# A change to a kernel

A Trainium2 kernel in Tile. Each change is traced through the code before it is run; then its result is given, and at the end why.

## The inputs

From the reference program:

~~~python
kernel_name = 'mk_seq_postln_d1_jaxref_r4_fa05a4'
~~~

The reference program's inputs, by name, type and shape:

~~~text
L0_attn_x: float32 [8, 1024, 256]
L0_attn_Wq: float32 [256, 256]
L0_attn_bq: float32 [256]
L0_attn_Wk: float32 [256, 256]
L0_attn_bk: float32 [256]
L0_attn_Wv: float32 [256, 256]
L0_attn_bv: float32 [256]
L0_attn_Wo: float32 [256, 256]
L0_attn_bo: float32 [256]
L0_ffn_router_w0: float32 [256, 32]
L0_ffn_wg0: float32 [32, 256, 128]
L0_ffn_wu0: float32 [32, 256, 128]
L0_ffn_wd0: float32 [32, 128, 256]
L0_ffn_router_w1: float32 [256, 32]
L0_ffn_wg1: float32 [32, 256, 128]
L0_ffn_wu1: float32 [32, 256, 128]
L0_ffn_wd1: float32 [32, 128, 256]
~~~

## The kernel

This version passes the check below.

~~~python
from collections import defaultdict
from contextlib import ExitStack, nullcontext
import numpy as np
import concourse.bass as bass
import concourse.tile as tile
from concourse import mybir
from concourse.bass import ds, ts
from concourse.masks import make_identity
from concourse._compat import with_exitstack
F32 = mybir.dt.float32
F32R = mybir.dt.float32r
BF16 = mybir.dt.bfloat16
I32 = mybir.dt.int32
U32 = mybir.dt.uint32
AF = mybir.ActivationFunctionType
ALU = mybir.AluOpType
AX = mybir.AxisListType
P = 128
B, L, D = 8, 1024, 256
H, DH = 16, 16
E, HID, TOPK = 32, 128, 2
NG = H // 4
NTB = L // P
NT = B * NTB
NV = B * 2 * NG
CAP = B * L
BLK = 128
NBLK = B * L * TOPK // BLK + E
EARLY = ((B - 1) * L * TOPK - E * (BLK - 1)) // BLK
NOWHERE = 1 << 22
EPS = 1e-5
SPB = 2 * NG * NTB
NS = B * SPB
LEAD = 4
FIRST = 3
DMA = 4
MAX, LAST, TABLES, TAIL, MAKE, PARTS, SCATTER = range(7)
RATES = {"pe": (0.28, 0.7), "dve": (0.4, 0.8), "act": (0.4, 0.8), "pool": (1.5, 1.5)}
BLOCK_RATES = {"pe": (0.5, 0.7), "dve": (0.8, 0.8), "act": (0.8, 0.8), "pool": (0.56, 0.6)}
PINNED = True
KQ = 96
QPARTS = (0, 1, 2, 0, 1, 0)
KPARTS = (0, 0, 0, 1, 1, 2)
def bc(ap, axis, n):
    ap = ap.unsqueeze(axis)
    shape = list(ap.shape)
    shape[axis] = n
    return ap.to_broadcast(shape)
@with_exitstack
def postln_attn_moe_kernel(ctx: ExitStack, tc: tile.TileContext, x, xt, w, small, bo, wgu0, wd0, wgu1, wd1,
                           rope, out):
    nc = tc.nc
    PSUM = bass.MemoryType.PSUM
    const = ctx.enter_context(tc.tile_pool(name="const", bufs=1))
    dram = ctx.enter_context(tc.tile_pool(name="dram", bufs=1, space=bass.MemoryType.DRAM))
    xs = [dram.tile([E * CAP, D], F32, name=f"xs{g}") for g in range(2)]
    md = [dram.tile([E * CAP, 2], F32, name=f"md{g}") for g in range(2)]
    yk = [dram.tile([2 * B * L + NBLK * BLK, D], F32, name=f"yk{g}") for g in range(2)]
    yd = dram.tile([B * L, D], F32, name="yd")
    qd = [dram.tile([H, 2, 6, DH // 2, L], BF16, name=f"qd{i}") for i in range(2)]
    kd = [dram.tile([H, 2, 6, DH // 2, L], BF16, name=f"kd{i}") for i in range(2)]
    avd = [dram.tile([H, 32, L], F32, name=f"avd{i}") for i in range(2)]
    rzd = [dram.tile([P, 64], F32, name=f"rzd{i}") for i in range(2)]
    xv = x.rearrange("b l d -> (b l) d").rearrange("(t p) d -> p t d", p=P)
    ydv = yd.rearrange("(t p) d -> p t d", p=P)
    order = tc.keep_in_program_order
    def load(dst, src):
        return order(nc.sync.dma_start(dst, src))
    class InOrder:
        pinned = False
        def __init__(self, engine):
            self.engine = engine
        def __getattr__(self, name):
            f = getattr(self.engine, name)
            return lambda *a, **k: order(f(*a, **k)) if InOrder.pinned else f(*a, **k)
    pe, act, dve, gps = (InOrder(e) for e in (nc.tensor, nc.scalar, nc.vector, nc.gpsimd))
    ident = const.tile([P, P], F32, name="ident")
    make_identity(nc, ident)
    epsc = const.tile([P, 1], F32, name="epsc")
    nc.vector.memset(epsc, EPS)
    iota_e = const.tile([P, E], F32, name="iota_e")
    nc.gpsimd.iota(iota_e, pattern=[[1, E]], base=0, channel_multiplier=0,
                   allow_small_or_imprecise_dtypes=True)
    iota_p = const.tile([P, 1], F32, name="iota_p")
    nc.gpsimd.iota(iota_p, pattern=[[1, 1]], base=0, channel_multiplier=1,
                   allow_small_or_imprecise_dtypes=True)
    count = const.tile([P, 2 * E], F32, name="count")
    nc.vector.memset(count, 0.0)
    make, attn, after, rest = (ExitStack() for _ in range(4))
    def pool(stack, name, bufs, side="left", **kw):
        return stack.enter_context(tc.tile_pool(name=name, bufs=bufs, side=side, **kw))
    t2, t4 = pool(rest, "t2", 2, "right"), pool(rest, "t4", 4, "right")
    t1, w4 = pool(after, "t1", 1, "right"), pool(after, "w4", 4, "right")
    a1, a2, a3 = (pool(attn, f"a{i}", i, "right") for i in (1, 2, 3))
    qs, ks, vt, free = [None] * 3, [None] * 3, [None] * 2, {}
    def ring(stack, i):
        r = pool(stack, f"ring{i}", 1, "right")
        qs[i] = r.tile([KQ + 3, 4, 512], BF16, name=f"qs{i}")
        ks[i] = r.tile([KQ + 3, 2, 4, 512], BF16, name=f"ks{i}")
    def values_of(stack, i):
        vt[i] = pool(stack, f"vt{i}", 1, "right").tile([P, NTB, H, DH + 1], F32, name=f"vt{i}")
    ring(attn, (NV - 1) % 3)
    values_of(attn, (B - 1) % 2)
    for step, what, i in ((NS - NTB, ring, (NV - 2) % 3), (NS - 2 * NTB, ring, (NV - 3) % 3),
                          (SPB * (B - 1), values_of, B % 2)):
        free[step] = ExitStack()
        what(free[step], i)
    wpool = pool(make, "wpool", 1)
    cs = wpool.tile([P, 2, L], F32, name="cs")
    wqT, wkT = ([wpool.tile([P, 2, 2, P], F32R, name=f"w{n}T{i}") for i in range(2)] for n in "qk")
    wvT = [wpool.tile([P, 2, D], F32R, name=f"wvT{i}") for i in range(2)]
    bqc = wpool.tile([P, 2], F32, name="bqc")
    bkc = wpool.tile([P, 2], F32, name="bkc")
    zero = wpool.tile([P, D], F32, name="zero")
    nowhere = wpool.tile([P, E, 2], F32, name="nowhere")
    identb = a1.tile([P, P], BF16, name="identb")
    nc.vector.tensor_copy(identb, ident)
    woT = [t1.tile([P, 2, D], F32R, name=f"woT{i}") for i in range(2)]
    wr = t1.tile([P, 2, 2 * E], F32, name="wr")
    bob = t1.tile([P, D], F32, name="bob")
    iota_k = t1.tile([P, 2], F32, name="iota_k")
    nc.gpsimd.iota(iota_k, pattern=[[1, 2]], base=0, channel_multiplier=0,
                   allow_small_or_imprecise_dtypes=True)
    onesb = t1.tile([P, P], BF16, name="onesb")
    nc.vector.memset(onesb, 1.0)
    before = t1.tile([P, P], BF16, name="before")
    nc.gpsimd.memset(before, 1.0)
    nc.gpsimd.affine_select(out=before, in_=before, compare_op=ALU.is_gt, fill=0.0, base=0,
                            pattern=[[1, P]], channel_multiplier=-1)
    iota_t = t1.tile([P, NT], F32, name="iota_t")
    nc.gpsimd.iota(iota_t, pattern=[[2 * P, NT]], base=0, channel_multiplier=2,
                   allow_small_or_imprecise_dtypes=True)
    p1 = pool(after, "p1", 3, space=PSUM)
    p2 = pool(attn, "p2", 2, space=PSUM)
    pa = pool(attn, "pa", 1, space=PSUM)
    w4k = pool(make, "w4k", 2)
    xp = pool(make, "xp", 2)
    rp = pool(make, "rp", 3)
    def ps2(name):
        return p2.tile([P, 2, 512], F32, tag="p2", name=name)
    def bank(name, dt=F32):
        return p1.tile([P, 512], dt, tag="p1", name=name)
    xin = {}
    def load_x(b, half):
        xin[b, half] = w4k.tile([P, 2, 512], F32, tag="xin", name=f"xin{b}_{half}")
        load(xin[b, half], xt[b, half])
    def split(hi, lo, src):
        nc.scalar.copy(hi, src)
        nc.vector.tensor_tensor(lo, src, hi, ALU.subtract)
    av = pa.tile([P, 512], F32, name="av")
    nc.vector.memset(av, 0.0)
    with tc.tile_pool(name="wload", bufs=1) as wl:
        wn = wl.tile([P, 4, 2, D], F32, name="wn")
        nc.scalar.dma_start(wn[:, 0:2], w[:, 0:2])
        for half in range(2):
            load_x(0, half)
        sm = wl.tile([P, 6], F32, name="sm")
        nc.scalar.dma_start(sm, small[:, 0:6])
        load(cs, rope)
        nc.scalar.dma_start(wn[:, 2:4], w[:, 2:4])
        bo1 = wl.tile([P, D], F32, name="bo1")
        load(bo1, bo.partition_broadcast(P))
        load(wr.rearrange("p c e -> p (c e)"), small[:, 6:])
        nc.vector.tensor_copy(bkc, sm[:, 0:2])
        nc.vector.tensor_copy(bqc, sm[:, 2:4])
        bvc = sm[:, 4:6]
        wof = wn[:, 3]
        for n, dst in enumerate((wkT, wqT, wvT, woT)):
            split(*(t if n >= 2 else t.rearrange("p c a m -> p c (a m)") for t in dst), wn[:, n])
        bvr = wl.tile([P, 2, P], F32, name="bvr")
        nc.vector.memset(bvr, 1.0)
        for c in range(2):
            nc.vector.tensor_scalar_mul(bvr[:, c, :], bvr[:, c, :], bvc[:, c : c + 1])
        ps = ps2("psbo")
        for c in range(2):
            nc.tensor.matmul(ps[:, 0, 0:D], bvr[:, c, :], wof[:, c, :], start=(c == 0), stop=(c == 1))
        nc.vector.tensor_tensor(bob, bo1, ps[:, 0, 0:D], ALU.add)
    for i in range(3):
        nc.gpsimd.memset(ks[i][KQ : KQ + 3], 1.0)
    for v in vt:
        nc.gpsimd.memset(v[:, :, :, DH:], 1.0)
    nc.gpsimd.memset(zero, 0.0)
    nc.gpsimd.memset(nowhere[:, :, 0], float(NOWHERE))
    nc.gpsimd.memset(nowhere[:, :, 1], 0.0)
    ptp = pool(make, "ptp", 6)
    def zeros(g, q):
        def first(a):
            return a.rearrange("(e n) d -> n e d", e=E)[0:P]
        load(first(xs[g])[:, ts(q, 8), :], bc(zero, 1, 8))
        if q == 0:
            load(first(md[g]), nowhere)
    xT, raw, pt = {}, {}, {}
    def products(out, lhs, rhs):
        steps = [(i, j, c) for i, j in ((0, 0), (0, 1), (1, 0)) for c in range(2)]
        for i, j, c in steps:
            pe.matmul(out, lhs(i, c), rhs(j, c), start=(i, j, c) == steps[0], stop=(i, j, c) == steps[-1])
    def split_x(b, half, eng):
        x = xin.pop((b, half))
        hi, lo = xT[b, half] = [xp.tile([P, 2, 512], F32R, tag=f"xT{i}", name=f"xT{b}_{half}_{i}") for i in range(2)]
        for c in range(2):
            yield 1, dict(act=0.5)
            act.copy(hi[:, c, :], x[:, c, :])
        for c in range(2):
            yield 1, dict(pool=1.2)
            eng.tensor_tensor(lo[:, c, :], x[:, c, :], hi[:, c, :], ALU.subtract)
    def project_qk(b, op, half):
        r = raw[b, op, half] = rp.tile([P, 2, 512], F32, tag="raw", name=f"raw{b}_{op}_{half}")
        x = xT[b, half]
        w, bias = ((wqT, bqc), (wkT, bkc))[op]
        for a in range(2):
            yield 1, dict(pe=1.28)
            ps = bank(f"psqk{b}_{op}_{half}_{a}")
            products(ps, lambda i, c: w[i][:, c, a, :], lambda j, c: x[j][:, c, :])
            yield 1, dict(act=0.57)
            act.activation(r[:, a, :], ps, AF.Identity, bias=bias[:, a : a + 1])
    def project_v(b, half):
        x = xT[b, half]
        for t in (0, 2):
            yield 1, dict(pe=1.28)
            ps = bank(f"psv{b}_{half}_{t}").rearrange("p (t d) -> p t d", t=2)
            for k in range(2):
                products(ps[:, k, :], lambda i, c: x[i][:, c, ts(t + k, P)], lambda j, c: wvT[j][:, c, :])
            yield 1, dict(act=0.48)
            act.copy(vt[b % 2][:, ds(half * 4 + t, 2), :, 0:DH], ps.rearrange("p t (h i) -> p t h i", h=H))
    def rotate(b, op, half, eng):
        r = raw.pop((b, op, half))
        t = w4k.tile([P, 2, 512], F32, tag="rt", name=f"rt{b}_{op}_{half}")
        h, m, l = pt[b, op, half] = [ptp.tile([P, 2, 512], BF16, tag="pt", name=f"pt{b}_{op}_{half}_{i}")
                                     for i in range(3)]
        cos, sin = (cs[:, i, ts(half, 512)] for i in range(2))
        for dst, by in ((t, sin), (r, cos)):
            for a in range(2):
                yield 0, dict(pool=1.22)
                eng.tensor_tensor(dst[:, a, :], r[:, a, :], by, ALU.mult)
        for a, sign in ((0, ALU.subtract), (1, ALU.add)):
            for dst in (h, r):
                yield 0, dict(pool=1.22)
                eng.tensor_tensor(dst[:, a, :], r[:, a, :], t[:, 1 - a, :], sign)
        for dst, a, b in ((m, r, h), (r, r, h), (l, r, m)):
            yield 0, dict(pool=2.1)
            eng.tensor_tensor(dst, a, b, ALU.subtract)
    def store_parts(b, op, half, heads=range(H)):
        src = pt[b, op, half]
        dst, parts = ((qd, QPARTS), (kd, KPARTS))[op]
        rows = ds(heads.start * 8, len(heads) * 8)
        for i in sorted(range(6), key=lambda i: parts[i]):
            load(dst[b % 2][heads.start : heads.stop, half, i], src[parts[i]][rows].rearrange("p a t -> p (a t)"))
    def unit(v):
        b, i = divmod(v, 2 * NG)
        return b, *divmod(i, NG)
    def load_stack(v, op):
        b, half, g = unit(v)
        src, dst = ((qd, qs[v % 3]), (kd, ks[v % 3]))[op]
        for i in range(2) if op else (half,):
            load(dst[0:KQ, i] if op else dst[0:KQ],
                 src[b % 2][ts(g, 4), i].rearrange("h b i (a t) -> (b i a) h t", a=2))
    negm = {}
    def max_tile(m):
        v, k = divmod(m, 2 * NTB)
        t, j = divmod(k, 4)
        if k == 0:
            negm[v] = a2.tile([P, 4, NTB // 2], F32, tag="negm", name=f"negm{v}")
        ps = ps2(f"psm{v}_{k}")
        for c in range(2):
            pe.matmul(ps[:, c, :], qs[v % 3][0:KQ, j, ts(t, P)],
                      ks[v % 3][0:KQ, c, j, :], start=True, stop=True)
        dve.tensor_reduce(negm[v][:, j, t : t + 1], ps.rearrange("p a n -> p (a n)"), AX.X,
                          ALU.max, negate=True)
    def finish_max(v):
        yield 0, {}
        n = negm.pop(v)
        p = a2.tile([P, 3, 4, NTB // 2], BF16, tag="negp", name=f"negp{v}")
        yield 0, dict(dve=0.1)
        dve.tensor_copy(p[:, 0], n)
        yield 1, dict(dve=0.2)
        dve.tensor_tensor(p[:, 1], n, p[:, 0], ALU.subtract)
        dve.tensor_tensor(n, n, p[:, 0], ALU.subtract)
        yield 1, dict(dve=0.1)
        dve.tensor_tensor(p[:, 2], n, p[:, 1], ALU.subtract)
        yield 1, dict(pe=0.06)
        ps = bank(f"psn{v}", BF16)[0:48, 0:P]
        pe.transpose(ps, p.rearrange("p s j t -> p (s j t)"), identb)
        yield 1, dict(act=0.16)
        nm = a2.tile([48, P], BF16, tag="nm", name=f"nm{v}")
        act.copy(nm, ps)
        act.dma_start(qs[v % 3][KQ : KQ + 3].rearrange("s j (t p) -> s (j t) p", p=P), nm)
    es = {}
    def score(v, c, j):
        if j == 0:
            es[v, c] = a3.tile([P, 4, 512], F32, tag="es", name=f"es{v}_{c}")
        ps = bank(f"pss{v}_{c}_{j}")
        pe.matmul(ps, ks[v % 3][:, c // 4, j, ts(c % 4, P)], qs[v % 3][:, j, :], start=True, stop=True)
        act.activation(es[v, c][:, j, :], ps, AF.Exp, scale=DH ** -0.5)
    def values(v, c):
        b, half, g = unit(v)
        e = es.pop((v, c))
        for j in range(4):
            pe.matmul(av[ds(32 * j, DH + 1), :], vt[b % 2][:, c, 4 * g + j, :], e[:, j, :],
                      start=(c == 0), stop=(c == NTB - 1))
        if c == NTB - 1:
            ev = a2.tile([P, 512], F32, tag="ev", name=f"ev{v}")
            act.copy(ev, av)
            load(avd[b % 2][ts(g, 4), :, ts(half, 512)], ev)
    def layernorm_stats(pool, rows, n, name):
        st = pool.tile([P, n, 6], F32, tag="bst", name=f"bst{name}")
        mv = pool.tile([P, n, 2], F32, tag="mv", name=f"mv{name}")
        for i in range(n):
            nc.vector.bn_stats(st[:, i, :], rows[:, i, :])
            nc.vector.bn_aggr(mv[:, i, :], st[:, i, :])
        nc.scalar.activation(mv[:, :, 1], mv[:, :, 1], AF.Sqrt, bias=epsc)
        nc.vector.reciprocal(mv[:, :, 1], mv[:, :, 1])
        return mv
    NH = NTB // 2
    S = 2 * NH
    def tail(b, half):
        nm = f"{b}_{half}"
        tiles = ds(b * NTB + half * NH, NH)
        def small(pool, shape, tag, dt=F32):
            return pool.tile(shape, dt, tag=tag, name=f"{tag}{nm}")
        yield 0, {}
        src = avd[b % 2][:, :, ts(half, 512)]
        z = small(t1, [P, 64], "z")
        load(z, src[:, DH, :].rearrange("h (t n) -> h t n", n=64))
        w = small(w4, [P, 2, 512], "w4")
        for c in range(2):
            load(w[:, c, :], src[ts(c, 8), 0:DH, :])
        rows = small(t2, [P, NH, D], "rows")
        load(rows, xv[:, tiles, :])
        yield DMA, dict(dve=0.5)
        rz = rzd[half]
        dve.reciprocal(z, z)
        load(rz, z)
        rzb = small(w4, [P, 2, 512], "w4")
        for c in range(2):
            load(rzb[:, c, :], bc(rz.rearrange("(h t) n -> h (t n)", h=H)[ts(c, 8)], 1, DH))
        yield 1, dict(pool=2.4)
        gps.tensor_tensor(rows, rows, bc(bob, 1, NH), ALU.add)
        ab = [small(w4, [P, 2, 512], "w4", F32R) for i in range(2)]
        for c in range(2):
            yield (2 * DMA, 1)[c], dict(dve=0.6)
            dve.tensor_tensor(w[:, c, :], w[:, c, :], rzb[:, c, :], ALU.mult)
        for c in range(2):
            yield 1, dict(act=0.5)
            act.copy(ab[0][:, c, :], w[:, c, :])
        for c in range(2):
            yield 1, dict(dve=0.6)
            dve.tensor_tensor(ab[1][:, c, :], w[:, c, :], ab[0][:, c, :], ALU.subtract)
        st = small(t2, [P, NH, 6], "bst")
        mv = small(t2, [P, NH, 2], "mv")
        for t in (0, 2):
            yield 1, dict(pe=1.28)
            ps = bank(f"pso{nm}_{t}").rearrange("p (t d) -> p t d", t=2)
            for k in range(2):
                products(ps[:, k, :], lambda i, c: ab[i][:, c, ts(t + k, P)], lambda j, c: woT[j][:, c, :])
            yield 1, dict(dve=0.6)
            r = rows[:, t : t + 2, :]
            dve.tensor_tensor(r, ps, r, ALU.add)
        for t in range(NH):
            yield 0, dict(dve=0.34)
            dve.bn_stats(st[:, t, :], rows[:, t, :])
        for t in (0, 2):
            yield 0, dict(dve=0.2)
            for i in (t, t + 1):
                dve.bn_aggr(mv[:, i, :], st[:, i, :])
        mean, var = mv[:, :, 0], mv[:, :, 1]
        v, r, t, nb = (small(t1, [P, NH], f"is{i}") for i in range(4))
        yield 0, dict(dve=0.2)
        dve.tensor_scalar_add(v, var, EPS)
        yield 0, dict(dve=0.3)
        dve.tensor_single_scalar(t.bitcast(I32), v.bitcast(I32), 1, op=ALU.logical_shift_right)
        dve.tensor_scalar(v, v, -0.5, None, op0=ALU.mult)
        yield 0, dict(dve=0.2)
        dve.tensor_scalar(r.bitcast(I32), t.bitcast(I32), -1.0, float(0x5F3759DF), op0=ALU.mult, op1=ALU.add)
        for i in range(3):
            yield 0, dict(dve=0.2)
            dve.tensor_tensor(t, r, r, ALU.mult)
            yield 0, dict(dve=0.2)
            dve.tensor_tensor(t, t, v, ALU.mult)
            yield 0, dict(dve=0.2)
            dve.scalar_tensor_tensor(r, t, 1.5, r, op0=ALU.add, op1=ALU.mult)
        yield 0, dict(dve=0.2)
        dve.scalar_tensor_tensor(nb, mean, -1.0, r, op0=ALU.mult, op1=ALU.mult)
        for t in range(NH):
            yield 1, dict(act=0.4)
            act.activation(rows[:, t, :], rows[:, t, :], AF.Identity, bias=nb[:, t : t + 1], scale=r[:, t : t + 1])
        load(ydv[:, tiles, :], rows)
        yT = small(w4, [P, 2, 512], "w4")
        for ic in range(2):
            yield 1, dict(pe=0.43)
            ps = bank(f"pst{nm}_{ic}")
            for t in range(NH):
                pe.transpose(ps[:, ts(t, P)], rows[:, t, ts(ic, P)], ident)
            yield 1, dict(act=0.48)
            act.copy(yT[:, ic, :], ps)
        lg = small(t1, [P, NH, 2 * E], "lg")
        yield 1, dict(pe=0.86)
        pl = bank(f"psl{nm}")[:, 0 : NH * 2 * E]
        for t in range(NH):
            for ic in range(2):
                pe.matmul(pl[:, ts(t, 2 * E)], yT[:, ic, ts(t, P)], wr[:, ic, :], start=(ic == 0), stop=(ic == 1))
        yield 1, dict(act=0.27)
        act.copy(lg.rearrange("p t e -> p (t e)"), pl)
        lg = lg.rearrange("p t (g e) -> p (t g) e", g=2)
        m = small(t1, [P, S], "rm")
        yield 1, dict(dve=0.34)
        dve.tensor_reduce(m, lg, AX.X, ALU.max)
        yield 0, dict(dve=0.34)
        dve.tensor_tensor(lg, lg, bc(m, 2, E), ALU.subtract)
        yield 1, dict(act=0.31)
        act.activation(lg, lg, AF.Exp)
        yield 1, dict(dve=0.34)
        dve.tensor_reduce(m, lg, AX.X, ALU.add)
        yield 0, dict(dve=0.2)
        dve.reciprocal(m, m)
        yield 0, dict(dve=0.34)
        dve.tensor_tensor(lg, lg, bc(m, 2, E), ALU.mult)
        m8 = small(t1, [P, S, 8], "m8")
        i8 = small(t1, [P, S, 8], "i8", U32)
        for s0 in (0, NH):
            yield 0, dict(dve=0.41)
            for s in range(s0, s0 + NH):
                dve.max(m8[:, s, :], lg[:, s, :])
        for s0 in (0, NH):
            yield 0, dict(dve=0.41)
            for s in range(s0, s0 + NH):
                dve.max_index(i8[:, s, :], m8[:, s, :], lg[:, s, :])
        ix = small(t1, [P, NH, 2, 2], "ix")
        mt = small(t4, [P, NH, 2, 2, 2], "mt")
        yield 1, dict(dve=0.1, pool=0.8)
        dve.tensor_copy(ix, i8[:, :, 0:2].rearrange("p (t g) k -> p t g k", g=2))
        for g in range(2):
            gps.tensor_tensor(mt[:, :, g, :, 0], bc(iota_t[:, tiles], 2, 2), bc(iota_k, 1, NH), ALU.add)
            gps.tensor_scalar_mul(mt[:, :, g, :, 1],
                                        m8[:, :, 0:2].rearrange("p (t g) k -> p t g k", g=2)[:, :, g, :], 0.5)
        oh = small(t1, [P, NH, 2, 2, E], "oh")
        yield 0, dict(dve=0.6)
        dve.tensor_tensor(oh.rearrange("p t g k e -> p (t g k) e"), bc(ix.rearrange("p t g k -> p (t g k)"), 2, E),
                          bc(iota_e, 1, 4 * NH), ALU.is_equal)
        oh = oh.rearrange("p t g k e -> p (t g) k e")
        c = small(t1, [P, NH, 2 * E], "rc", BF16)
        cum = small(t1, [P, NH + 1, 2 * E], "rcum", BF16)
        yield 0, dict(dve=0.4)
        dve.tensor_tensor(c.rearrange("p t (g e) -> p (t g) e", g=2), oh[:, :, 0, :], oh[:, :, 1, :], ALU.add)
        dve.memset(cum[:, 0, :], 0.0)
        for t in range(NH):
            yield 0, dict(dve=0.2)
            dve.tensor_tensor(cum[:, t + 1, :], cum[:, t, :], c[:, t, :], ALU.add)
        yield 1, dict(pe=0.35)
        n = NH * 2 * E
        ps = bank(f"psk{nm}")
        flat, total = ps[:, 0:n], ps[:, n : n + 2 * E]
        pe.matmul(flat, before, c.rearrange("p t e -> p (t e)"), start=True, stop=False)
        pe.matmul(flat, onesb, cum[:, 0:NH, :].rearrange("p t e -> p (t e)"), start=False, stop=True)
        pe.matmul(total, onesb, cum[:, NH, :], start=True, stop=True)
        r = small(t1, [P, NH, 2 * E], "rr")
        yield 1, dict(dve=0.5)
        dve.tensor_tensor(r, flat.rearrange("p (t e) -> p t e", t=NH), bc(count, 1, NH), ALU.add)
        dve.tensor_tensor(count, count, total, ALU.add)
        yield 0, dict(dve=0.6)
        dve.tensor_tensor(oh, oh, bc(r.rearrange("p t (g e) -> p (t g) e", g=2), 2, 2), ALU.mult)
        rk = small(t1, [P, NH * 4], "rk")
        spos = small(t4, [P, NH * 4], "spos", I32)
        yield 0, dict(dve=0.6)
        dve.tensor_reduce(rk, oh.rearrange("p s k e -> p (s k) e"), AX.X, ALU.add)
        yield 0, dict(dve=0.2)
        dve.scalar_tensor_tensor(spos, ix.rearrange("p t g k -> p (t g k)"), float(CAP), rk, op0=ALU.mult, op1=ALU.add)
        if half and b >= B - 2:
            flow(TABLES, 0, tables(b == B - 2))
        flow(SCATTER - 4 * (b == B - 1), 1, scatter(b, rows, mt, spos))
    def scatter(b, rows, mt, spos):
        yield 1, {}
        for g in range(2):
            for dst, name in ((xs, "rows"), (md, "meta")):
                for t in range(NH):
                    for k in range(2):
                        yield (t == 0 and k == 0), dict(pool=1.04)
                        i = (t * 2 + g) * 2 + k
                        sca = nc.gpsimd.indirect_dma_start(
                            out=dst[g][:, :],
                            out_offset=bass.IndirectOffsetOnAxis(ap=spos[:, i : i + 1], axis=0),
                            in_=rows[:, t, :] if dst is xs else mt[:, t, g, k, :], in_offset=None)
                        tc.declare_no_dep(sca.ins, group=f"{name}{g}", reason="each row has a slot of its own")
                        tc.add_to_no_dep_group(f"{name}{g}", sca.ins)
                        if b == B - 1 and g == 0:
                            tc.declare_no_dep(sca.ins, group="early", reason="these blocks were full before")
                            tc.add_to_no_dep_group("late", sca.ins)
    E2 = 2 * E
    upto = t1.tile([E2, E2], F32, name="upto")
    grp = t1.tile([E2, 2, P], F32, name="grp")
    iota_b = t1.tile([E2, NBLK], F32, name="iota_b")
    base_e, last_e, used = (t1.tile([E2, 1], F32, name=n) for n in ("base_e", "last_e", "used"))
    nc.gpsimd.memset(upto, 1.0)
    nc.gpsimd.affine_select(out=upto, in_=upto, compare_op=ALU.is_ge, fill=0.0, base=0,
                            pattern=[[1, E2]], channel_multiplier=-1)
    nc.gpsimd.memset(upto[0:E, E:E2], 0.0)
    nc.gpsimd.memset(grp, 0.0)
    for g in range(2):
        nc.gpsimd.memset(grp[ts(g, E), g, :], 1.0)
    nc.gpsimd.iota(iota_b, pattern=[[1, NBLK]], base=0, channel_multiplier=0,
                   allow_small_or_imprecise_dtypes=True)
    nc.gpsimd.iota(base_e, pattern=[[1, 1]], base=0, channel_multiplier=CAP,
                   allow_small_or_imprecise_dtypes=True)
    nc.vector.tensor_scalar_add(base_e[E:E2], base_e[E:E2], float(-E * CAP))
    nc.vector.tensor_scalar(last_e, base_e, float((E - 1) * CAP), float(BLK), op0=ALU.is_equal, op1=ALU.mult)
    nc.vector.memset(used, 0.0)
    table = {}
    def tables(early):
        nm = "A" if early else "B"
        nblk = EARLY if early else NBLK
        cols = t1.tile([E2, 8], F32, tag="cols", name=f"cols{nm}")
        cnt, nb, ends, first, lim, off = (cols[:, i : i + 1] for i in range(6))
        nbi = t1.tile([E2, 1], I32, tag="nbi", name=f"nbi{nm}")
        r = [t1.tile([E2, NBLK], F32, tag=f"r{i}", name=f"r{nm}{i}") for i in range(4)]
        ge, ind, pos, lo = (i[:, 0:nblk] for i in r)
        b = iota_b[:, 0:nblk]
        yield 1, dict(dve=0.5)
        dve.tensor_tensor(ge[:, 0:E2], count[0:E2], ident[0:E2, 0:E2], ALU.mult)
        dve.tensor_reduce(cnt, ge[:, 0:E2], AX.X, ALU.add)
        yield 0, dict(dve=0.4)
        dve.tensor_scalar_add(nbi, cnt, 0.0 if early else float(BLK - 1))
        dve.tensor_scalar(lim, cnt, float(-BLK), 0.0, op0=ALU.add, op1=ALU.max)
        dve.tensor_single_scalar(nbi, nbi, BLK.bit_length() - 1, op=ALU.logical_shift_right)
        yield 0, dict(dve=0.4)
        dve.tensor_copy(nb, nbi)
        dve.tensor_tensor(nb, nb, used, ALU.subtract)
        yield 1, dict(pe=0.1)
        ps = bank(f"pse{nm}")[0:E2, 0:1]
        pe.matmul(ps, upto, nb, start=True, stop=True)
        yield 1, dict(dve=0.5)
        dve.tensor_copy(ends, ps)
        dve.tensor_tensor(first, ends, nb, ALU.subtract)
        dve.tensor_tensor(off, first, used, ALU.subtract)
        yield 0, dict(dve=0.6)
        dve.tensor_scalar(ge, b, ends, None, op0=ALU.is_ge)
        dve.tensor_scalar(pos, b, off, float(BLK), op0=ALU.subtract, op1=ALU.mult)
        dve.scalar_tensor_tensor(ind, b, first, ge, op0=ALU.is_ge, op1=ALU.subtract)
        if early:
            yield 0, dict(dve=0.6)
            dve.scalar_tensor_tensor(pos, pos, base_e, ind, op0=ALU.add, op1=ALU.mult)
            dve.tensor_scalar(used, first, -1.0, float(EARLY), op0=ALU.mult, op1=ALU.add)
            dve.tensor_scalar(used, used, 0.0, nb, op0=ALU.max, op1=ALU.min)
            dve.tensor_tensor(used, used, grp[:, 0, 0:1], ALU.mult)
        else:
            yield 0, dict(dve=0.6)
            dve.tensor_scalar(lo, pos, lim, None, op0=ALU.min)
            dve.tensor_tensor(pos, pos, lo, ALU.subtract)
            yield 0, dict(dve=0.6)
            dve.tensor_tensor(pos, pos, ind, ALU.mult)
            dve.scalar_tensor_tensor(lo, lo, base_e, ind, op0=ALU.add, op1=ALU.mult)
            yield 0, dict(dve=0.3)
            dve.scalar_tensor_tensor(ind, ge, last_e, pos, op0=ALU.mult, op1=ALU.add)
        gs = range(1 if early else 2)
        for what, src in (("e", ge), ("r", pos if early else lo)) + (() if early else (("o", ind),)):
            yield 1, dict(pe=0.5)
            ps = bank(f"pst{nm}{what}")[:, 0 : 2 * NBLK].rearrange("p (g n) -> p g n", g=2)
            for g in gs:
                pe.matmul(ps[:, g, 0:nblk], grp[:, g, :], src, start=True, stop=True)
            yield 1, dict(dve=0.5)
            for g in gs:
                at, n = (0, EARLY) if early else ((EARLY, NBLK - EARLY), (NBLK, NBLK))[g]
                src = ps[:, g, 0:n]
                if what == "e":
                    dve.tensor_scalar_min(table["br"][0:1, ds(at, n)], src[0:1], float(E - 1))
                elif what == "r":
                    dve.tensor_copy(table["br"][32:33, ds(at, n)], src[32:33])
                else:
                    dve.tensor_copy(table["o"][:, ds(at, n)], src)
    todo = defaultdict(list)
    def at(step, task):
        todo[step].append(task)
    flows, now = [], [-1 << 20]
    left = defaultdict(float)
    def flow(priority, slot, gen):
        flows.append([priority, slot, {}, gen, len(flows)])
        advance(flows[-1], max(slot, now[0]))
    def advance(f, slot):
        try:
            gap, f[2] = next(f[3])
            f[1] = slot + gap
        except StopIteration:
            flows[:] = [i for i in flows if i is not f]
    def run(slot, rates):
        now[0] = slot
        for e, (rate, most) in rates.items():
            left[e] = min(left[e] + rate, most)
        while True:
            for f in sorted(flows, key=lambda f: f[0]):
                if f[1] <= slot and (f[0] == MAX or all(left[e] > 0 for e in f[2])):
                    for e, t in f[2].items():
                        left[e] -= t
                    advance(f, slot)
                    break
            else:
                return
    def make_parts(b, op, half):
        yield from rotate(b, op, half, gps)
        yield DMA // 2, {}
        store_parts(b, op, half)
    def make_qkv(b):
        for half in range(2):
            yield from split_x(b, half, gps)
            yield 2, {}
        for op, half in ((1, 0), (1, 1), (0, 0), (0, 1)):
            yield from project_qk(b, op, half)
            flow(PARTS, 0, make_parts(b, op, half))
            if op == 0:
                yield from project_v(b, half)
    for b in range(1, B):
        s0 = SPB * (b - 1) if b > 1 else -NTB - LEAD
        for half in range(2):
            at(s0 - 4 + half, lambda b=b, h=half: load_x(b, h))
        at(s0, lambda b=b: flow(MAKE, 0, make_qkv(b)))
    for step, stack in free.items():
        at(step, stack.close)
    at(SPB * (B - 2) + 58, make.close)
    for v in range(2, NV):
        for op in (1, 0):
            at(NTB * (v - 2) + (FIRST if v % (2 * NG) == 0 else 0), lambda v=v, o=op: load_stack(v, o))
    for v in range(NV):
        at(NTB * v - LEAD - 1, lambda v=v: flow(MAX, 2 * (NTB * v - LEAD), finish_max(v)))
    for b in range(B):
        for half in range(2):
            step = SPB * b + NG * NTB * (half + 1) + 1
            at(step, lambda b=b, h=half, s=step: flow(LAST if b == B - 1 else TAIL, 2 * s, tail(b, h)))
    def through(gen):
        for _ in gen:
            pass
    for half in range(2):
        through(split_x(0, half, nc.vector))
    for op, half in ((1, 0), (1, 1), (0, 0), (0, 1)):
        through(project_qk(0, op, half))
        through(rotate(0, op, half, nc.gpsimd if (op, half) == (0, 1) else nc.vector))
    for half in range(2):
        through(project_v(0, half))
    for op, half, n in ((1, 0, 4), (1, 1, 4), (1, 0, H), (0, 0, 4)):
        store_parts(0, op, half, range(4) if n == 4 else range(4, H))
    for op in (1, 0):
        load_stack(0, op)
    for op, half in ((1, 1), (0, 0)):
        store_parts(0, op, half, range(4, H))
    for op in (1, 0):
        load_stack(1, op)
    store_parts(0, 0, 1)
    for i in range(8):
        g, q = divmod(i, 4)
        at(8 * i, lambda g=g, q=q: zeros(g, q))
    weights = ((wgu0, wd0), (wgu1, wd1))
    wts = [[None, None], [None, None]]
    def open_weights(stack, g, i, side):
        shape, n = (([P, E, 2, 2, HID], 2), ([P, E, D], 4))[i]
        t = wts[g][i] = pool(stack, f"we{g}_{i}", 1, side).tile(shape, F32, name=f"we{g}_{i}")
        if i == 0:
            t = t.rearrange("p e i j f -> p e (i j f)")
        return [lambda q=q: load(t[:, ts(q, n)], weights[g][i][:, ts(q, n)]) for q in range(E // n)]
    mp, ex = {}, [ExitStack() for _ in range(2)]
    def open_tables():
        kp = pool(ctx, "kp", 1)
        table["far"] = kp.tile([P, 1], F32, name="far")
        nc.gpsimd.memset(table["far"], float(NOWHERE))
        table["br"] = kp.tile([33, 2 * NBLK], I32, name="br")
        table["o"] = kp.tile([P, 2 * NBLK], BF16, name="tab")
    def open_experts():
        for n in (2, 3, 4, 9):
            mp[n] = pool(ctx, f"m{n}", n)
        for i, part in enumerate(open_weights(ex[0], 0, 0, "left")):
            at(NS - 2 * SPB // NG + 2 + i, part)
    def open_down():
        for i, part in enumerate(open_weights(ex[0], 0, 1, "left")):
            at(NS - NTB + 2 + i // 2, part)
    at(SPB * (B - 1) + 1, open_tables)
    at(NS - 2 * SPB // NG + 1, open_experts)
    at(NS - NTB + 1, open_down)
    def tasks(step):
        for task in todo.pop(step, []):
            task()
    for step in sorted(todo):
        if step < -NTB - LEAD:
            tasks(step)
    for step in range(-NTB - LEAD, NS + 1):
        m = 2 * (step + NTB + LEAD)
        more = m < 2 * NTB * NV
        v, c = divmod(step, NTB)
        live = 0 <= step < NS
        InOrder.pinned = PINNED
        tasks(step)
        if live:
            score(v, c, 0)
        if more:
            max_tile(m)
        if live:
            score(v, c, 1)
        if step >= 1:
            values(*divmod(step - 1, NTB))
        run(2 * step, RATES)
        if live:
            score(v, c, 2)
        if more:
            max_tile(m + 1)
        if live:
            score(v, c, 3)
        run(2 * step + 1, RATES)
    InOrder.pinned = False
    attn.close()
    st, expert, row0 = {}, {}, {}
    xload = []
    AHEAD = 4
    m2, m3, m4, m9 = (mp[n] for n in (2, 3, 4, 9))
    def registers(engine, row, g, n, top, into, after):
        with tc.issue_after(after) if after is not None else nullcontext():
            _, v = nc.values_load_multi_w_load_instructions(
                table["br"][row : row + 1, ds(g * NBLK + n, AHEAD)], engines=[engine], min_val=0, max_val=top,
                skip_runtime_bounds_check_because="the table holds no others")
        for i in range(AHEAD):
            into[g, n + i] = v[i]
    def fetch(g, n):
        if n % AHEAD == 0:
            registers(mybir.EngineType.SP, 32, g, n, E * CAP - BLK, row0, xload[-1] if xload else None)
        r0 = row0.pop((g, n))
        xb = m4.tile([P, D], F32, tag="xb", name=f"xb{g}_{n}")
        mb = m9.tile([P, 2], F32, tag="mb", name=f"mb{g}_{n}")
        for dst, src in ((xb, xs), (mb, md)):
            ld = load(dst, src[g][ds(r0, BLK), :])
            if g == 0 and n < EARLY:
                tc.declare_no_dep(ld.ins, group="late", reason="these blocks were full before")
                tc.add_to_no_dep_group("early", ld.ins)
        xload.append(ld.ins)
        st[g, n] = [xb, mb]
    def turn(g, n):
        xb, mb = st[g, n]
        ps = banks("px", f"px{g}_{n}")[:, 0 : 2 * BLK].rearrange("p (j n) -> p j n", j=2)
        for j in range(2):
            order(nc.tensor.transpose(ps[:, j, :], xb[:, j:D:2], ident))
        xbT = m2.tile([P, 2, BLK], F32, tag="xbT", name=f"xbT{g}_{n}")
        order(nc.vector.tensor_copy(xbT, ps))
        i = g * NBLK + n
        to = m9.tile([P, 1], I32, tag="to", name=f"to{g}_{n}")
        if g == 0 and n < EARLY:
            order(nc.vector.tensor_copy(to, mb[:, 0:1]))
        else:
            a = m2.tile([P, 1], F32, tag="a", name=f"a{g}_{n}")
            order(nc.vector.scalar_tensor_tensor(a, iota_p, table["o"][:, i : i + 1], table["far"],
                                                 op0=ALU.is_lt, op1=ALU.mult))
            order(nc.vector.tensor_tensor(a, a, mb[:, 0:1], ALU.add))
            order(nc.vector.scalar_tensor_tensor(to, iota_p, float(2 * B * L + n * BLK), a, op0=ALU.add, op1=ALU.min))
        st[g, n] = [xbT, mb, to]
    def up(g, n):
        xbT = st[g, n][0]
        wgu = wts[g][0]
        if n == 0:
            registers(mybir.EngineType.PE, 0, g, 0, E - 1, expert, None)
        e = expert[g, n]
        pgu = banks("pg", f"pgu{g}_{n}")
        for j in range(2):
            mm = order(nc.tensor.matmul(pgu[:, 0 : 2 * HID], xbT[:, j, :],
                                        wgu[:, ds(e, 1), :, j, :].rearrange("p e i f -> p (e i) f"),
                                        start=(j == 0), stop=(j == 1)))
        if n % AHEAD == AHEAD - 1 and n + 1 < NBLK:
            registers(mybir.EngineType.PE, 0, g, n + 1, E - 1, expert, mm.ins)
        h = m2.tile([P, HID], F32, tag="h", name=f"h{g}_{n}")
        order(nc.scalar.activation(h, pgu[:, 0:HID], AF.Silu))
        order(nc.vector.tensor_tensor(h, h, pgu[:, HID : 2 * HID], ALU.mult))
        st[g, n].append(h)
    def turn_h(g, n):
        h = st[g, n][3]
        ps = banks("ph", f"ph{g}_{n}")[:, 0:BLK]
        order(nc.tensor.transpose(ps, h, ident))
        hT = m2.tile([P, BLK], F32, tag="hT", name=f"hT{g}_{n}")
        order(nc.scalar.copy(hT, ps))
        st[g, n].append(hT)
    def down(g, n):
        _, mb, to, _, hT = st.pop((g, n))
        e = expert.pop((g, n))
        pyt = banks("py", f"py{g}_{n}")[:, 0:D]
        order(nc.tensor.matmul(pyt, hT, wts[g][1][:, ds(e, 1), :].rearrange("p e f -> p (e f)"), start=True,
                               stop=True))
        yb = m3.tile([P, D], F32, tag="yb", name=f"yb{g}_{n}")
        order(nc.scalar.activation(yb, pyt, AF.Copy, scale=mb[:, 1:2]))
        sca = nc.gpsimd.indirect_dma_start(out=yk[g][:, :],
                                           out_offset=bass.IndirectOffsetOnAxis(ap=to[:, 0:1], axis=0),
                                           in_=yb, in_offset=None)
        tc.declare_no_dep(sca.ins, group=f"yk{g}", reason="each row has a slot of its own")
        tc.add_to_no_dep_group(f"yk{g}", sca.ins)
    def group(g, between):
        for n in range(NBLK + 7):
            for lag, stage in ((0, fetch), (5, up), (3, turn), (6, turn_h), (7, down)):
                if 0 <= n - lag < NBLK:
                    stage(g, n - lag)
            between(n)
    one, own = ExitStack(), {}
    ring5 = pool(one, "ring", 5, space=PSUM)
    def banks(tag, name):
        if own:
            return own[tag].tile([P, 512], F32, tag=tag, name=name)
        return ring5.tile([P, 512], F32, tag="ring", name=name)
    parts = []
    def between(n):
        tasks(NS + 1 + n)
        run(2 * NS + 2 + n, BLOCK_RATES)
        if n == EARLY - 2:
            while flows:
                run(now[0] + 1, BLOCK_RATES)
        if n == EARLY:
            one.close()
            after.close()
            rest.close()
            for tag in ("px", "pg", "ph", "py"):
                own[tag] = pool(ctx, tag, 2, space=PSUM)
            for i in range(2):
                parts.extend(open_weights(ex[1], 1, i, "right"))
        elif parts and n % 2:
            parts.pop(0)()
    group(0, between)
    ex[0].close()
    fp = ctx.enter_context(tc.tile_pool(name="fp", bufs=1))
    f3 = ctx.enter_context(tc.tile_pool(name="f3", bufs=6))
    f4 = ctx.enter_context(tc.tile_pool(name="f4", bufs=4))
    acc = fp.tile([P, NT, D], F32, name="acc")
    ov = out.rearrange("b l d -> (b l) d").rearrange("(t p) d -> p t d", p=P)
    part = {}
    def rows_in(g, ct, i):
        if g == 0:
            load(acc[:, ts(i, ct), :], ydv[:, ts(i, ct), :])
        r = part[g, i] = f3.tile([P, 2, 2, D], F32, tag="r", name=f"r{g}_{i}")
        load(r[:, 0:ct].rearrange("p t k d -> p t (k d)"),
             yk[g][0 : 2 * B * L].rearrange("(t p k) d -> p t (k d)", p=P, k=2)[:, ts(i, ct), :])
    def pair(g, ct, i):
        r = part[g, i]
        nc.gpsimd.tensor_tensor(r[:, 0:ct, 0, :], r[:, 0:ct, 0, :], r[:, 0:ct, 1, :], ALU.add)
    def add(g, ct, i):
        rows = acc[:, ts(i, ct), :]
        nc.vector.tensor_tensor(rows, rows, part.pop((g, i))[:, 0:ct, 0, :], ALU.add)
    def between(n):
        ct, every = 2, 4
        i, k = divmod(n - 1, every)
        for when, lag, task in ((0, 0, rows_in), (1, 1, pair), (2, 2, add)):
            if k == when and 0 <= i - lag < NT // ct:
                task(0, ct, i - lag)
    group(1, between)
    ex[1].close()
    CT = 2
    NF = NT // CT
    done = []
    for i in range(4):
        rows_in(1, CT, i)
    for i in range(NF):
        if i + 4 < NF:
            rows_in(1, CT, i + 4)
        pair(1, CT, i)
        add(1, CT, i)
        rows = acc[:, ts(i, CT), :]
        mv = layernorm_stats(f4, rows, CT, f"f{i}")
        nb = f4.tile([P, CT], F32, tag="nb", name=f"nbf{i}")
        nc.vector.scalar_tensor_tensor(nb, mv[:, :, 0], -1.0, mv[:, :, 1], op0=ALU.mult, op1=ALU.mult)
        for j in range(CT):
            nc.scalar.activation(rows[:, j, :], rows[:, j, :], AF.Identity, bias=nb[:, j : j + 1],
                                 scale=mv[:, j, 1:2])
        done.append(lambda i=i, rows=rows: load(ov[:, ts(i, CT), :], rows))
        if i >= 3:
            done[i - 3]()
    for store in done[-3:]:
        store()
def rope_table():
    inv = np.float32(1.0) / np.float32(10000.0) ** (np.arange(0, DH, 2, dtype=np.float32) / np.float32(DH))
    freqs = np.outer(inv, np.arange(L, dtype=np.float32))
    rows = np.stack([np.cos(freqs), np.sin(freqs)], axis=1).astype(np.float32)
    return np.ascontiguousarray(np.tile(rows, (H, 1, 1)))
def kernel_arrays(inputs):
    def a(name):
        return np.asarray(inputs["L0_" + name])
    def columns(v):
        return v.reshape(H, 2, DH // 2).transpose(0, 2, 1).reshape(P, 2)
    x = a("attn_x")
    w = [a(f"attn_W{n}").T.reshape(2, P, D) for n in "kqvo"]
    for i in range(2):
        w[i] = w[i].reshape(2, P, H, 2, DH // 2).transpose(0, 1, 3, 2, 4).reshape(2, P, D)
    router = np.stack([a(f"ffn_router_w{g}").reshape(2, P, E) for g in range(2)], axis=2)
    arrays = {
        "x": x,
        "xt": x.reshape(B, 2, 512, 2, P).transpose(0, 1, 4, 3, 2),
        "w": np.stack(w).transpose(2, 0, 1, 3),
        "small": np.concatenate([columns(a("attn_bk")), columns(a("attn_bq")), a("attn_bv").reshape(2, P).T,
                                 router.transpose(1, 0, 2, 3).reshape(P, 4 * E)], axis=1),
        "bo": a("attn_bo"),
    }
    for g in range(2):
        gu = np.stack([a(f"ffn_w{n}{g}").reshape(E, P, 2, HID) for n in "gu"], axis=1)
        arrays[f"wgu{g}"] = gu.transpose(2, 0, 1, 3, 4).reshape(P, E, 4 * HID)
        arrays[f"wd{g}"] = a(f"ffn_wd{g}").transpose(1, 0, 2)
    arrays["rope"] = rope_table()
    return {f"in_{name}": np.ascontiguousarray(v) for name, v in arrays.items()}
def kernel(**inputs):
    import concourse.bacc as _bacc
    from concourse.bass_utils import run_bass_kernel_spmd as _run
    nc = _bacc.Bacc("TRN2", target_bir_lowering=False, num_devices=1)
    arrays = kernel_arrays(inputs)
    args = [nc.dram_tensor(name, a.shape, mybir.dt.from_np(a.dtype), kind="ExternalInput").ap()
            for name, a in arrays.items()]
    args.append(nc.dram_tensor("out_0_dram", (B, L, D), F32, kind="ExternalOutput").ap())
    with tile.TileContext(nc) as tc:
        postln_attn_moe_kernel(tc, *args)
    r = _run(nc, [arrays], core_ids=[0])
    return r.results[0]["out_0_dram"]
~~~

## The check

Each version is built for the chip and then run in the instruction-level simulator with its race detector on. The run must end, and the outputs must be finite and agree with the reference within bounds. A version can fail by a data race, a semaphore race, a deadlock, NaN or inf, wrong values, a read of memory that it has not written, or a refusal by the build. The simulator fills memory that was never written with NaN and refuses most reads of bytes that still belong to an earlier tile. Tile gives a tile its slot at its first write; tiles of one tag take their slots in the order in which the code first writes them, while other ready work may be reordered; a deadlock over slots is found when the kernel is built.

## Change 1, to the kernel above

~~~diff
--- before.py
+++ after.py
@@ -34,8 +34,8 @@
 LEAD = 4
 FIRST = 3
 DMA = 4
-MAX, LAST, TABLES, TAIL, MAKE, PARTS, SCATTER = range(7)
-RATES = {"pe": (0.28, 0.7), "dve": (0.4, 0.8), "act": (0.4, 0.8), "pool": (1.5, 1.5)}
+MAX, TABLES, TAIL, MAKE, SCATTER, PARTS = range(6)
+RATES = {"pe": (0.28, 0.7), "dve": (0.18, 0.8), "act": (0.3, 0.8), "pool": (1.5, 1.5)}
 BLOCK_RATES = {"pe": (0.5, 0.7), "dve": (0.8, 0.8), "act": (0.8, 0.8), "pool": (0.56, 0.6)}
 PINNED = True
 KQ = 96
@@ -89,7 +89,7 @@
     make, attn, after, rest = (ExitStack() for _ in range(4))
     def pool(stack, name, bufs, side="left", **kw):
         return stack.enter_context(tc.tile_pool(name=name, bufs=bufs, side=side, **kw))
-    t2, t4 = pool(rest, "t2", 2, "right"), pool(rest, "t4", 4, "right")
+    t2, t4 = pool(rest, "t2", 3, "right"), pool(rest, "t4", 4, "right")
     t1, w4 = pool(after, "t1", 1, "right"), pool(after, "w4", 4, "right")
     a1, a2, a3 = (pool(attn, f"a{i}", i, "right") for i in (1, 2, 3))
     qs, ks, vt, free = [None] * 3, [None] * 3, [None] * 2, {}
@@ -277,7 +277,7 @@
         dve.tensor_tensor(n, n, p[:, 0], ALU.subtract)
         yield 1, dict(dve=0.1)
         dve.tensor_tensor(p[:, 2], n, p[:, 1], ALU.subtract)
-        yield 1, dict(pe=0.06)
+        yield 2, dict(pe=0.06)
         ps = bank(f"psn{v}", BF16)[0:48, 0:P]
         pe.transpose(ps, p.rearrange("p s j t -> p (s j t)"), identb)
         yield 1, dict(act=0.16)
@@ -300,6 +300,7 @@
         if c == NTB - 1:
             ev = a2.tile([P, 512], F32, tag="ev", name=f"ev{v}")
             act.copy(ev, av)
+            left["act"] -= 0.48
             load(avd[b % 2][ts(g, 4), :, ts(half, 512)], ev)
     def layernorm_stats(pool, rows, n, name):
         st = pool.tile([P, n, 6], F32, tag="bst", name=f"bst{name}")
@@ -466,7 +467,7 @@
         dve.scalar_tensor_tensor(spos, ix.rearrange("p t g k -> p (t g k)"), float(CAP), rk, op0=ALU.mult, op1=ALU.add)
         if half and b >= B - 2:
             flow(TABLES, 0, tables(b == B - 2))
-        flow(SCATTER - 4 * (b == B - 1), 1, scatter(b, rows, mt, spos))
+        flow(SCATTER, 1, scatter(b, rows, mt, spos))
     def scatter(b, rows, mt, spos):
         yield 1, {}
         for g in range(2):
@@ -588,6 +589,8 @@
                 if f[1] <= slot and (f[0] == MAX or all(left[e] > 0 for e in f[2])):
                     for e, t in f[2].items():
                         left[e] -= t
+                    for e in ("dve", "act"):
+                        left[e] += f[2].get("pe", 0)
                     advance(f, slot)
                     break
             else:
@@ -596,6 +599,8 @@
         yield from rotate(b, op, half, gps)
         yield DMA // 2, {}
         store_parts(b, op, half)
+        if (b, op, half) == (B - 1, 0, 1):
+            make.close()
     def make_qkv(b):
         for half in range(2):
             yield from split_x(b, half, gps)
@@ -612,7 +617,6 @@
         at(s0, lambda b=b: flow(MAKE, 0, make_qkv(b)))
     for step, stack in free.items():
         at(step, stack.close)
-    at(SPB * (B - 2) + 58, make.close)
     for v in range(2, NV):
         for op in (1, 0):
             at(NTB * (v - 2) + (FIRST if v % (2 * NG) == 0 else 0), lambda v=v, o=op: load_stack(v, o))
@@ -621,7 +625,7 @@
     for b in range(B):
         for half in range(2):
             step = SPB * b + NG * NTB * (half + 1) + 1
-            at(step, lambda b=b, h=half, s=step: flow(LAST if b == B - 1 else TAIL, 2 * s, tail(b, h)))
+            at(step, lambda b=b, h=half, s=step: flow(TAIL, 2 * s, tail(b, h)))
     def through(gen):
         for _ in gen:
             pass
~~~

### Trace

1. The hunks, in order.
 - Priorities: `MAX, TABLES, TAIL, MAKE, SCATTER, PARTS`. LAST is gone and PARTS is now behind SCATTER. RATES dve goes 0.4 to 0.18, act 0.4 to 0.3.
 - Pool `t2` goes from 2 to 3 slots (tags rows, bst, mv).
 - `finish_max` waits 2 slots before its transpose; no new buffer.
 - `values` charges `left["act"]` 0.48.
 - `scatter` has plain SCATTER priority, also for batch 7.
 - `run` credits dve and act with each flow's pe time.
 - `make.close` moves from step 442 into `make_parts` of (7, 0, 1).
 - Batch 7's tails run at TAIL.

2. Names. `left` is assigned as a local of the kernel function before the step loop, and `values` first runs there, so the closure finds it. LAST is left in no line. `make` is an earlier local. These close.

3. Space of `t2`. rows is 4*256*4 = 4096 bytes, bst 96, mv 32: about 4.2 KiB more per partition on the right side. The printed code does not show the remaining headroom in closed form, as ring and weight pools come and go. The growth is small, so no total is formed.

4. Does `make.close` keep the left stack in order? `open_tables` opens `kp` on the left at step 64*7+1 = 449, slot 898. `make_qkv(7)` starts at step 384, slot 768. One rotate costs 8*1.22 + 3*2.1 = 16.06 of pool, four cost 64, at 1.5 a slot 43 slots. SCATTER now goes first: 32 scatters of 1.04 make 33.3, or 22 slots per tail. With two scatters in the way and a start near slot 795, the last store falls near 885, some 10 slots before 898. It looks in time, with a small margin.

5. Is `project_v(7, 1)` traced before the close? It needs two pe items of 1.28 at 0.28, about 9 slots, and MAKE goes ahead of PARTS. The rotate needs 11 slots plus `DMA // 2`, behind older rotates in the list. The reads of xT come first on this estimate.

6. Does `load_stack(56)` find its data? It is traced at step 8*54+3 = 435, slot 870, and needs three rotates of batch 7 stored by then: 32 slots of pool plus up to 44 for two scatters, from about 795, gives about 871. If a store is traced later, the load would take batch 5's rows from the same DRAM buffer. This stays possible, not shown.

7. Slots of tags. `rows` of tail k waits for the scatter of tail k-3, 192 slots earlier; that closes. `w4` rotates five writes over four slots; a later tail's `w` needs the earlier one's `w` finished, an early stage, so no cycle is seen.

8. The forced drain. At n == EARLY - 2 = 78, `while flows` runs everything, so the late tables and batch 7's scatters are traced before block 80 is fetched (EARLY = (14336-4064)//128 = 80). The lower scatter priority for batch 7 closes here.

9. The early tables have no such drain. `fetch(0, 0)` runs first in `group(0, between)`, before `between(0)`, and calls `registers(... 32, g, n ...)`, which reads `table["br"][32:33, 0:4]`. The last `run` before it is slot 2*512+1 = 1025. The writes are `dve.tensor_scalar_min(table["br"][0:1, ...` and `dve.tensor_copy(table["br"][32:33, ...`, in `tables(True)`. That flow is created only at the end of tail (6, 1), which starts at step 448+1, slot 898.

10. How long is a tail in dve? Items: 0.5 + 1.2 + 1.2 + 1.2 + 1.36 + 0.4 + 0.7 + 1.8 + 0.2 = 8.56 up to `nb`; softmax 1.56; max and index 1.64; ix, oh, c and cum 1.9; the rest 1.9. The sum is 15.56. At the former 0.4 that is about 39 slots. At 0.18 it is 86, less the pe credit.

11. The pe credit: a tail's own pe is 2.56 + 0.86 + 0.86 + 0.35 = 4.63, and `min(left[e] + rate, most)` cuts any unspent excess to 0.8 at the next slot. In middle batches `make_qkv` adds 12*1.28 = 15.4. There is no batch 8, so after about slot 855 that source is gone.

12. Tail (6, 1) alone, by hand. Slots 898 to 911 go to the loads and gaps (4, 1, 8). The w stages run 911 to 917, pe and adds to 922, statistics to about 930, the nine 0.2 steps to about 946 at one per slot or slower. Activations, transposes and the router take until about 961, with dve refilled only to 0.8. Softmax ends near 964, the eight `max` and `max_index` near 975, one-hot and cum near 985, the count stages near 998. `finish_max` takes 0.4 every 16 slots up to v = 63, about six times, adding about 11 slots: near 1009.

13. Correction to step 12: it is not alone. Tail (6, 0) starts at slot 834 and by the same count ends near 930, ahead in the list at the same priority. It holds the dve from 911 to about 930. Tail (6, 1) then ends nearer 1020, and (7, 0), started at 962, takes dve in the gaps.

14. `tables(True)` after that: dve 0.5 + 0.4 + 0.4 + 0.5 + 0.6 + 0.6 + 0.5 + 0.5 = 4.0, with 1.1 credited, so about 16 slots. Even from 1009 it reaches 1025; from 1020 it passes it. `scatter(6, 1)` needs 22 slots of pool as well, and only batch 7's scatters carry the "late" exemption because earlier ones are meant to be traced before the fetches.

15. What does the fetch then meet? `open_tables` only memsets `far`; nothing else writes `br`. The SP register load would be traced ahead of any writer, so no dependency protects it, and it reads bytes that nobody wrote. If the tables just make it but the scatter does not, a later block can read `xs` rows that are still unfilled beyond the first 128 per expert. Both are reads before the write.

16. Weighing: the late early-tables is the fault most likely met, since tail (6, 1) overruns by count; the margins in steps 4 and 6 are lesser risks. The counts rest on a hand schedule with some slack. The forecast is a read of never-written memory, in the table or in the gathered rows.

Verdict before the run: it reads memory that it has not written, or goes out of bounds (chance of passing: 30 in 100).

### Result

The version read memory that it had not written, or went out of bounds.

~~~text
RuntimeError: Attempt to read data for sbuf tensor br_17548 (id: 1252) accessed memory that's potentially conflicting with
  - cs_135 (line 109, id: 19)
~~~

## Trying a fix

Step 15 found it, on steps 9 to 14: `br_17548` (id 1252) is `table["br"]`, read by `registers` before `tables(True)` is traced; its unwritten bytes still count as those of `cs_135` (id 19, line 109), from the closed `wpool`. The early tables and scatters need a drain before `group(0, between)`.

~~~diff
--- before.py
+++ after.py
@@ -814,4 +814,7 @@
         elif parts and n % 2:
             parts.pop(0)()
+    while flows:
+        run(now[0] + 1, BLOCK_RATES)
+    now[0] = 2 * NS + 1
     group(0, between)
     ex[0].close()
~~~

The loop traces tail (6, 1), `tables(True)` and `scatter(6, 1)` before `fetch(0, 0)`, so table and rows have writers. Resetting `now` lets tail (7, 1) start at slot 1026; the drain at n = 78 still covers it. Nothing earlier moves, and no tile is added. Tail (7, 0) is drained too. What stays open is step 6: a late store before `load_stack(56)` would now show as wrong values. Chance of passing: 77 in 100.

The patched version passed the check.

The run confirms that writers traced before `fetch(0, 0)` cure the read, and its agreeing values close the doubt about `load_stack(56)`; the patched version was not run on a chip. Draining every flow adds more order than needed: what remains of tail (7, 0) gives up its interleaving with the early blocks. Lines before the drain, and the slower pacing, stay. Raising the dve rate in `RATES` is another place to mend.

## Why change 1 failed

Tile orders a read only after writes already traced. With the read traced ahead of its writers, it had no write to wait for. Before the change, dve at 0.4 finished the early tables in time; the drain at `EARLY - 2` comes too late for block 0.

A chip would be harmed by the same order: the registers would take whatever bytes lie there as row numbers, with no runtime bounds check because of `skip_runtime_bounds_check_because`. Not run on a chip.

The trace in hindsight. Steps 9, 10 and 14 decided it. Step 3's three tags add 4224 bytes per partition, which is about 4.1 KiB and not 4.2. Steps 11 to 14 rest on hand-scheduled slots. The message settles step 4: `make` closed before `kp` opened. Step 6's doubt falls too, since the patched version leaves the steps up to `NS` as they were and its values agree. The unfilled `xs` rows of step 15 were not reached in the failing run; in the patched version the drain traces `scatter(6, 1)` before the first fetch.

To carry over. When a change lowers a rate or priority that paces deferred work, total that work up to the first reader that is traced unconditionally, and look for a drain before that reader, because Tile orders a read only after writes already traced.
